# A change to a kernel

A Trainium2 kernel in Tile for eight cores. Each change is traced through the code before it is run; then its result is given, and at the end why.

## The inputs

From the reference program:

~~~python
kernel_name = 'mk_xattn_ffn_d1_seqx_r4_3fc444'
~~~

The reference program's inputs, by name, type and shape, before any split over the cores:

~~~text
x: bfloat16 [128, 128, 256]
ctx_1024: bfloat16 [128, 128, 256]
L0_xattn_Wq: bfloat16 [256, 256]
L0_xattn_Wk: bfloat16 [256, 256]
L0_xattn_Wv: bfloat16 [256, 256]
L0_xattn_lambda_q1: bfloat16 [8]
L0_xattn_lambda_q2: bfloat16 [8]
L0_xattn_lambda_k1: bfloat16 [8]
L0_xattn_lambda_k2: bfloat16 [8]
L0_ffn_gate_w: bfloat16 [16, 256]
L0_ffn_w_gate: bfloat16 [16, 256, 128]
L0_ffn_w_up: bfloat16 [16, 256, 128]
L0_ffn_w_down: bfloat16 [16, 128, 256]
L0_ffn_ws_gate: bfloat16 [256, 128]
L0_ffn_ws_up: bfloat16 [256, 128]
L0_ffn_ws_down: bfloat16 [128, 256]
~~~

## The kernel

This version passes the check below. Parts that the changes do not touch are left out, as marked.

~~~python
from collections import deque
import concourse.bass as bass
import concourse.tile as tile
from concourse import mybir
from concourse.replica_groups import CoreAddress, get_dma_mask_from_physical, logical_to_physical_core_id
BF = mybir.dt.bfloat16
F16 = mybir.dt.float16
F32 = mybir.dt.float32
U32 = mybir.dt.uint32
I32 = mybir.dt.int32
ACT = mybir.ActivationFunctionType
ALU = mybir.AluOpType
AX = mybir.AxisListType
P = 128
NB = 16
D = 256
NE = 16
GROUPS = [[2 * g, 2 * g + 1] for g in range(8)]
R_LO = 1e-30
CHUNKS = [list(range(0, 8)), list(range(8, 13)), list(range(13, 16))]
def input_shard_spec():
    s = ("core_a", "core_b", "hbm")
    return {"x": (s, None, None), "ctx_1024": (s, None, None)}
def to_rank0(arm):
    phys = logical_to_physical_core_id(arm.logical - arm.logical % 8, arm.pa.node_id)
    a = CoreAddress.from_physical(phys)
    return a.pnc, a.rid, get_dma_mask_from_physical(arm.pa.phys, phys)
def kernel(tc, ins, outs):
# ... lines 29 to 32 left out
    with ExitStack() as es:
        ET = mybir.EngineType
        es.enter_context(tc.manual_schedule(engines={ET.PE, ET.Activation, ET.DVE, ET.Pool}))
        cp = es.enter_context(tc.tile_pool(name="const", bufs=1))
        pp = es.enter_context(tc.tile_pool(name="persist", bufs=1))
        wk = es.enter_context(tc.tile_pool(name="work", bufs=2))
        es_att = ExitStack()
        dp = es.enter_context(tc.tile_pool(name="dram", bufs=1, space=bass.MemoryType.DRAM))
        ps_sc = es.enter_context(tc.tile_pool(name="ps_sc", bufs=3, space=bass.MemoryType.PSUM))
        ps_av = es.enter_context(tc.tile_pool(name="ps_av", bufs=2, space=bass.MemoryType.PSUM))
        ps_ms = es.enter_context(tc.tile_pool(name="ps_ms", bufs=3, space=bass.MemoryType.PSUM))
        ap_ = es_att.enter_context(tc.tile_pool(name="attn", bufs=1))
        wa = es_att.enter_context(tc.tile_pool(name="wattn", bufs=2))
        def ms(name, dt=F32, parts=P):
            return ps_ms.tile([parts, 512 if dt == F32 else 1024], dt, tag="ms", name=name)
        x_sb = pp.tile([P, NB, D], BF, name="x_sb")
        ctx_sb = ap_.tile([P, NB, D], BF, name="ctx_sb")
        wnat = {nm: ap_.tile([P, 2, D], BF, name="nat" + nm) for nm in ("Wq", "Wk", "Wv")}
        def ldx(gi, qx_, qc_):
            lo, hi = GROUPS[gi][0], GROUPS[gi][-1] + 1
            qx_.dma_start(x_sb[:, lo:hi, :], x_in[lo:hi].rearrange("b t d -> t b d"))
            qc_.dma_start(ctx_sb[:, lo:hi, :], ctx_in[lo:hi].rearrange("b t d -> t b d"))
        def ldw(nm, q):
            q.dma_start(wnat[nm][:], ins["L0_xattn_" + nm][:, :].rearrange("(c p) i -> p c i", p=P))
        ldx(0, nc.sync, nc.scalar)
        ldw("Wq", nc.sync)
        ldw("Wk", nc.scalar)
        ldw("Wv", nc.sync)
        lv = ap_.tile([P, 4, 8], BF, name="lv")
        for i, nm in enumerate(("lambda_q1", "lambda_k1", "lambda_q2", "lambda_k2")):
            nc.scalar.dma_start(lv[:, i, :], ins["L0_xattn_" + nm].rearrange("(o n) -> o n", o=1).to_broadcast([P, 8]))
        ldx(1, nc.sync, nc.sync)
        ldx(2, nc.sync, nc.sync)
        gnat = ap_.tile([NE, D], BF, name="gnat")
        nc.sync.dma_start(gnat[:], ins["L0_ffn_gate_w"][:, :])
        wgu = [cp.tile([P, NE + 1, 2, P], BF, name=f"wgu{z}") for z in range(2)]
        wd = cp.tile([P, NE + 1, D], BF, name="wd")
        ones = cp.tile([P, P], BF, name="ones")
        nc.vector.memset(ones[:], 1.0)
        onesh = cp.tile([P, P], F16, name="onesh")
        nc.vector.memset(onesh[:], 1.0)
        ident = cp.tile([P, P], BF, name="ident")
        nc.gpsimd.affine_select(ident[:], ones[:], pattern=[[1, P]], compare_op=ALU.is_equal, fill=0.0, base=0, channel_multiplier=-1)
        identh = cp.tile([P, P], F16, name="identh")
        nc.gpsimd.affine_select(identh[:], onesh[:], pattern=[[1, P]], compare_op=ALU.is_equal, fill=0.0, base=0, channel_multiplier=-1)
        mh = cp.tile([P, 4], F32, name="mh")
        nc.vector.memset(mh[:], -0.5)
        Va = ap_.tile([P, 8, NE, 17], BF, name="Va")
        nc.vector.memset(Va[:, :, :, 16:17], 1.0)
        Qx = [pp.tile([P, 8, 2, 256], BF, name=f"Qx{i}") for i in range(3)]
        nc.vector.memset(Qx[0][:], 0.0)
        nc.gpsimd.memset(Qx[1][:], 0.0)
        nc.vector.memset(Qx[2][:], 0.0)
        su = cp.tile([P, P], BF, name="su")
        lti = cp.tile([NE, NE], BF, name="lti")
        io = cp.tile([P, NE], F32, name="io")
        iot = cp.tile([NE, 40], F32, name="iot")
        zt = cp.tile([P, D], F16, name="zt")
        jm = cp.tile([P, 8], F32, name="jm")
        WT = {}
        def wtrans(nm):
            wt = cp.tile([P, 2, D], BF, name="T" + nm)
            pt = ms("ptw", BF)
            for kk in range(2):
                for c in range(2):
                    nc.tensor.transpose(pt[:, kk * D + c * P:kk * D + (c + 1) * P], wnat[nm][:, c, kk * P:(kk + 1) * P], ident[:])
            if nm == "Wv":
                nc.vector.tensor_copy(wt[:].rearrange("p k d -> p (k d)"), pt[:, 0:512])
            else:
                nc.scalar.copy(
                    wt[:].rearrange("p k (g i j) -> p (k g) i j", i=8, j=8),
                    pt[:, 0:512].rearrange("p (g j i) -> p g i j", i=8, j=8))
            WT[nm] = wt
        def late_setup():
            nc.vector.memset(zt[:], 0.0)
            nc.gpsimd.affine_select(su[:], ones[:], pattern=[[1, P]], compare_op=ALU.is_gt, fill=0.0, base=0, channel_multiplier=-1)
            yield
            nc.gpsimd.affine_select(lti[:], ones[0:NE, 0:NE], pattern=[[1, NE]], compare_op=ALU.is_ge, fill=0.0, base=0, channel_multiplier=-1)
            nc.gpsimd.iota(io[:], pattern=[[1, NE]], base=0, channel_multiplier=0, allow_small_or_imprecise_dtypes=True)
            nc.gpsimd.iota(iot[:], pattern=[[P, 40]], base=0, channel_multiplier=0, allow_small_or_imprecise_dtypes=True)
            nc.vector.reduce_sum(jm[:], ident[:].rearrange("p (a j) -> p j a", j=8), axis=AX.X)
            yield
        def late_loads():
            for gi in range(3, len(GROUPS)):
                ldx(gi, nc.sync, nc.sync)
                yield from rest(3)
            for h in range(2):
                for z, nm in ((0, "w_gate"), (1, "w_up")):
                    yield from rest(3)
                    nc.sync.dma_start(wgu[z][:, 8 * h:8 * h + 8, :, :].rearrange("p e c m -> p e (c m)"), ins["L0_ffn_" + nm][8 * h:8 * h + 8].rearrange("e (p c) m -> p e (c m)", c=2))
                yield from rest(3)
                nc.sync.dma_start(wd[:, 8 * h:8 * h + 8, :], ins["L0_ffn_w_down"][8 * h:8 * h + 8].rearrange("e m h -> m e h"))
            yield from rest(2)
            nc.sync.dma_start(wgu[0][:, NE, :, :].rearrange("p c m -> p (c m)"), ins["L0_ffn_ws_gate"][:, :].rearrange("(p c) m -> p (c m)", c=2))
            nc.sync.dma_start(wgu[1][:, NE, :, :].rearrange("p c m -> p (c m)"), ins["L0_ffn_ws_up"][:, :].rearrange("(p c) m -> p (c m)", c=2))
            nc.sync.dma_start(wd[:, NE, :], ins["L0_ffn_ws_down"][:, :])
            for c2 in range(2):
                for q in range(0, TMs[c2], 8):
                    yield from rest(3)
                    n = min(8, TMs[c2] - q)
                    nc.sync.dma_start(xsd[c2][P * q:P * (q + n), :].rearrange("(p s) d -> p s d", p=P), zt[:].unsqueeze(1).to_broadcast([P, n, D]))
        x1 = pp.tile([P, NB, D], F32, name="x1")
        xn2 = pp.tile([P, NB, D], F16, name="xn2")
        xn2T = pp.tile([P, 2, NB * P], F16, name="xn2T")
        ob = xn2[:].bitcast(BF)
        st1 = pp.tile([P, NB, 6], F32, name="st1")
        mv1 = pp.tile([P, NB, 2], F32, name="mv1")
        ve1 = pp.tile([P, NB], F32, name="ve1")
        nm1 = pp.tile([P, NB], F32, name="nm1")
        nm2 = pp.tile([P, NB], F32, name="nm2")
        rs1 = pp.tile([P, NB], F32, name="rs1")
        st2 = pp.tile([P, NB, 6], F32, name="st2")
        mv2 = pp.tile([P, NB, 2], F32, name="mv2")
        ve2 = pp.tile([P, NB], F32, name="ve2")
        rs2 = pp.tile([P, NB], F32, name="rs2")
        Rall = pp.tile([P, NB, 32], F32, name="Rall")
        lamn = cp.tile([P, 1], F32, name="lamn")
        gwT = cp.tile([P, 2, NE], BF, name="gwT")
        def small_setup():
            lp = ap_.tile([P, 2, 8], F32, name="lp")
            nc.vector.tensor_mul(lp[:, 0, :], lv[:, 0, :], lv[:, 1, :])
            nc.vector.tensor_mul(lp[:, 1, :], lv[:, 2, :], lv[:, 3, :])
            ls = ap_.tile([P, 2], F32, name="ls")
            nc.vector.reduce_sum(ls[:], lp[:], axis=AX.X)
            le = ap_.tile([P, 2], F32, name="le")
            nc.scalar.activation(le[:], ls[:], ACT.Exp)
            nc.vector.tensor_sub(lamn[:], le[:, 1:2], le[:, 0:1])
            nc.vector.tensor_scalar(lamn[:], lamn[:], -0.8, None, ALU.add)
            yield
            pt = ms("ptg", BF)
            for kk in range(2):
                nc.tensor.transpose(pt[:, kk * NE:(kk + 1) * NE], gnat[:].rearrange("p (d two) -> p two d", two=2)[:, kk, :], ident[0:NE, 0:NE])
            nc.vector.tensor_copy(gwT[:], pt[:, 0:2 * NE].rearrange("p (k e) -> p k e", k=2))
            yield
        G = {}
        live = [0]
        done = [-1]
        tail = [False]
        def acq(n=1):
            while live[0] + n > 3:
                yield
            live[0] += n
        def rel(n=1):
            live[0] -= n
        slots = {"t": 2, "c": 4}
        def take(k):
            while slots[k] == 0:
                yield
            slots[k] -= 1
        def rest(n):
            for _ in range(n):
                yield
        def prep(gi):
            grp = GROUPS[gi]
            n = len(grp)
            b0 = grp[0]
            gs = slice(b0, b0 + n)
            for b in grp:
                nc.vector.bn_stats(st1[:, b, :], x_sb[:, b, :])
                nc.vector.bn_aggr(mv1[:, b, :], st1[:, b, :])
                yield
            nc.vector.tensor_scalar(ve1[:, gs], mv1[:, gs, 1], 1e-5, None, ALU.add)
            nc.gpsimd.tensor_tensor(rs1[:, gs], ve1[:, gs], mh[:, 0:n], ALU.pow)
            yield
            xT = wa.tile([P, 2, n * P], F16, tag="xT", name="xT")
            cT = wa.tile([P, 2, n * P], BF, tag="cT", name="cT")
# ... lines 199 to 210 left out
            for b in grp:
                xn = wa.tile([P, D], F16, bufs=4, name="xn")
# ... lines 213 to 228 left out
            QT = wa.tile([P, 2, n * P], BF, tag="QT", name="QT")
            KT = wa.tile([P, 2, n * P], BF, bufs=3, tag="KT", name="KT")
# ... lines 231 to 257 left out
        def scores(b, c, rr):
            qx, KT, bi = G[b]
            if c == 0 and rr == 0:
                cur[b] = (wa.tile([P, 32, P], BF, name="E"), wa.tile([P, 32, 16], F32, name="A"))
            E = cur[b][0]
            scs = []
            for r in range(2):
                sc = ps_sc.tile([P, 512], F32, tag="sc", name="sc")
                scs.append((r, sc))
                lo = 64 * r
                nc.tensor.matmul(
                    sc[:].rearrange("p (j t) -> p j t", j=4),
                    KT[lo:lo + 64, c, bi * P:(bi + 1) * P],
                    qx[lo:lo + 64, 4 * rr:4 * rr + 4, c, bi * P:(bi + 1) * P],
                    start=True, stop=True)
            for r, sc in scs:
                s0 = c * 16 + r * 8 + rr * 4
                nc.scalar.activation(E[:, s0:s0 + 4, :], sc[:].rearrange("p (j t) -> p j t", t=P), ACT.Exp, scale=0.35355339059327373)
        avt = {}
        def avs(b, c, rr):
            E, A = cur[b]
            va = Va[:, b % 8]
            if rr == 0:
                avt[b, c] = ps_av.tile([P, 16, 17], F32, tag="av", name="av")
            av = avt[b, c]
            for s in [*range(4 * rr, 4 * rr + 4), *range(8 + 4 * rr, 12 + 4 * rr)]:
                nc.tensor.matmul(av[:, s, :], E[:, c * 16 + s, :], va[:, c * 8 + s // 2, :], start=True, stop=True)
        def norm(b, c):
            A = cur[b][1]
            av = avt.pop((b, c))
            cs = slice(c * 16, c * 16 + 16)
            nc.vector.reciprocal(Rall[:, b, cs], av[:, :, 16])
            nc.vector.tensor_tensor(A[:, cs, :], av[:, :, 0:16], Rall[:, b, cs].unsqueeze(2).to_broadcast([P, 16, 16]), ALU.mult)
        posted = [-1]
        def post(b):
            A = cur.pop(b)[1]
            Av = A[:].rearrange("p (h two) d -> p h two d", two=2)
            yield
            t1 = wa.tile([P, 16, 16], F32, name="t1")
            nc.vector.scalar_tensor_tensor(t1[:], Av[:, :, 1, :], lamn[:, 0:1], Av[:, :, 0, :], ALU.mult, ALU.add)
            yield
            (nc.vector if tail[0] else nc.gpsimd).tensor_tensor(x1[:, b, :], t1[:].rearrange("p h d -> p (h d)"), x_sb[:, b, :], ALU.add)
            yield
            yield
            nc.vector.bn_stats(st2[:, b, :], x1[:, b, :])
            nc.vector.bn_aggr(mv2[:, b, :], st2[:, b, :])
            nc.vector.tensor_scalar(ve2[:, b:b + 1], mv2[:, b, 1:2], 1e-5, None, ALU.add)
            yield
            nc.gpsimd.tensor_tensor(rs2[:, b:b + 1], ve2[:, b:b + 1], mh[:, 0:1], ALU.pow)
# ... lines 307 to 321 left out
        def slow_batch(i):
            one = lambda t: t[:, bass.ds(i, 1), :].rearrange("p a d -> p (a d)")
            sw = lambda shape, dt, name: wa.tile(shape, dt, bufs=1, name="slow_" + name)
# ... lines 325 to 345 left out
            A = wk.tile([P, 32, 16], F32, tag="sil", name="slow_A")
            for c in range(2):
                for r in range(4):
# ... lines 349 to 358 left out
                    df = wk.tile([P, 4, P], F32, tag="sila", bufs=1, name="slow_df")
# ... lines 360 to 393 left out
        def guard(ci):
# ... lines 395 to 398 left out
            R = Rall[:, b0:b0 + nb, :].rearrange("p b s -> p (b s)")
            gd = pp.tile([P, 4], F32, name=f"gd{ci}")
            okb = pp.tile([P, 1], BF, name=f"okb{ci}")
            nc.vector.tensor_reduce(gd[:, 0:1], R, axis=AX.X, op=ALU.min)
            nc.vector.tensor_reduce(gd[:, 1:2], R, axis=AX.X, op=ALU.max)
            nc.vector.tensor_scalar(gd[:, 2:3], gd[:, 0:1], R_LO, None, ALU.is_ge)
            nc.vector.tensor_scalar(gd[:, 3:4], gd[:, 1:2], 1e30, None, ALU.is_le)
            nc.vector.tensor_tensor(okb[:], gd[:, 2:3], gd[:, 3:4], ALU.mult)
            yield
            yield from acq()
            pf = ms("pf")
            nc.tensor.matmul(pf[0:1, 0:1], okb[:], ones[:, 0:1], start=True, stop=True)
            yield
            fl = pp.tile([1, 1], I32, name=f"fl{ci}")
            nc.vector.tensor_scalar(fl[:], pf[0:1, 0:1], 127.5, None, ALU.is_lt)
            rel()
            yield
            yield from acq(3)
            fv = nc.values_load(fl[0:1, 0:1], engines=[ET.PE, ET.Activation, ET.DVE, ET.Pool, ET.SP], min_val=0, max_val=1, skip_runtime_bounds_check_because="the result of a comparison is 0 or 1")
            with tc.If(fv > 0):
                with tc.For_i(b0, b0 + nb) as i:
                    slow_batch(i)
            rel(3)
            guarded.append(ci)
            yield
        guarded = []
        fin_b = set()
        def gate(ci):
            bs = CHUNKS[ci]
            nb = len(bs)
            L = pp.tile([P, nb, NE], F32, name=f"L{ci}")
            M8 = pp.tile([P, nb, 8], F32, name=f"M8{ci}")
            I8 = pp.tile([P, nb, 8], U32, name=f"I8{ci}")
            yield from guard(ci)
            yield from acq()
            pl = ms("pl")
            for i, b in enumerate(bs):
                for kk in range(2):
                    nc.tensor.matmul(pl[:, i * NE:(i + 1) * NE], xn2T[:, kk, b * P:(b + 1) * P], gwT[:, kk, :], start=(kk == 0), stop=(kk == 1))
            yield
            nc.vector.tensor_copy(L[:].rearrange("p b e -> p (b e)"), pl[:, 0:nb * NE])
            rel()
            for i in range(nb):
                nc.vector.max(M8[:, i, :], L[:, i, :])
                if i % 3 == 2:
                    yield
            for i in range(nb):
                nc.vector.max_index(I8[:, i, :], M8[:, i, :], L[:, i, :])
                if i % 3 == 2:
                    yield
            If = pp.tile([P, nb, 2], F32, name=f"If{ci}")
            nc.vector.tensor_copy(If[:], I8[:, :, 0:2])
            m1 = pp.tile([P, nb, NE], BF, name=f"m1{ci}")
            m2 = pp.tile([P, nb, NE], BF, name=f"m2{ci}")
            iob = io[:].unsqueeze(1).to_broadcast([P, nb, NE])
            for m, i in ((m1, 0), (m2, 1)):
                nc.vector.tensor_tensor(m[:], iob, If[:, :, i:i + 1].to_broadcast([P, nb, NE]), ALU.is_equal)
            G["m", ci] = (m1, m2)
            sg = pp.tile([P, nb, 2], F32, name=f"sg{ci}")
            G["w", ci] = sg
            G["M8", ci] = M8
            yield
        def weights(ci):
            sg, M8 = G["w", ci], G["M8", ci]
            nb = len(CHUNKS[ci])
            nc.vector.tensor_scalar(sg[:], M8[:, :, 0:2], -1.0, 80.0, ALU.mult, ALU.min)
            yield
            nc.scalar.activation(sg[:], sg[:], ACT.Exp)
            yield
            nc.vector.tensor_scalar(sg[:], sg[:], 1.0, None, ALU.add)
            nc.vector.reciprocal(sg[:], sg[:])
            sm = pp.tile([P, nb], F32, name=f"sm{ci}")
            nc.vector.tensor_tensor(sm[:], sg[:, :, 0], sg[:, :, 1], ALU.add)
            yield
            nc.vector.tensor_scalar(sm[:], sm[:], 1e-20, None, ALU.add)
            nc.vector.reciprocal(sm[:], sm[:])
            nc.vector.scalar_tensor_tensor(sg[:], sm[:].unsqueeze(2).to_broadcast([P, nb, 2]), 2.5, sg[:], ALU.mult, ALU.mult)
            yield
        def act_h(pg, pu, n, h):
            if tail[0]:
                s = wk.tile([P, 512], BF, tag="sil", name="sil")
                nc.scalar.activation(s[:, 0:n], pg, ACT.Silu)
                yield
                nc.vector.tensor_tensor(h, s[:, 0:n], pu, ALU.mult)
            else:
                s = wk.tile([P, 512], F32, tag="sil", name="th")
                nc.scalar.activation(s[:, 0:n], pg, ACT.Tanh, scale=0.5)
                yield
                a = wk.tile([P, 512], F32, tag="sila", bufs=1, name="sila")
                nc.vector.scalar_tensor_tensor(a[:, 0:n], s[:, 0:n], 1.0, pg, ALU.add, ALU.mult)
                nc.vector.scalar_tensor_tensor(h, a[:, 0:n], 0.5, pu, ALU.mult, ALU.mult)
        def shared(ci, hsh):
            bs = CHUNKS[ci]
            for i in range(0, len(bs), 4):
                n = min(4, len(bs) - i) * P
                t0 = bs[i] * P
                yield from acq(2)
                pg, pu = ms("pg"), ms("pu")
                for pz, z in ((pg, 0), (pu, 1)):
                    for kk in range(2):
                        nc.tensor.matmul(pz[:, 0:n], wgu[z][:, NE, kk, :], xn2T[:, kk, t0:t0 + n], start=(kk == 0), stop=(kk == 1))
                yield
                yield from act_h(pg[:, 0:n], pu[:, 0:n], n, hsh[:, i * P:i * P + n])
                rel(2)
                yield
        TMs = [2 * len(c) + 15 for c in CHUNKS[:2]]
        xsd, yd = [], []
        for ci in range(2):
            xsd.append(dp.tile([TMs[ci] * P, D], F16, name=f"xsd{ci}"))
            yd.append(dp.tile([TMs[ci] * P, D], BF, name=f"yd{ci}"))
        def par(gens, width):
            act = []
            gens = deque(gens)
            while gens or act:
                if gens and len(act) < width:
                    act.append(gens.popleft())
                for g in list(act):
                    if next(g, "end") == "end":
                        act.remove(g)
                yield
        def tiles(ci, t0, n, xs, et, yv):
            yield from take("t")
            yield from acq()
            pt = ms("pxs", F16)
            for i in range(n):
                for kk in range(2):
                    nc.tensor.transpose(pt[:, kk * 512 + i * P:kk * 512 + (i + 1) * P], xs[:, t0 % 8 + i, :].rearrange("p (d two) -> p two d", two=2)[:, kk, :], identh[:])
            yield
            xsT = wk.tile([P, 2, 512], F16, name="xsT")
            nc.vector.tensor_copy(xsT[:, :, 0:n * P], pt[:].rearrange("p (k t) -> p k t", k=2)[:, :, 0:n * P])
            rel()
            yield
            yield from acq(2)
            ev = []
            for i in range(n):
                ev.append(nc.values_load(et[0:1, t0 + i:t0 + i + 1], engines=[ET.PE], min_val=0, max_val=NE - 1, skip_runtime_bounds_check_because="clamped to 15 by the min above and a count of true comparisons is never negative"))
            pg, pu = ms("pg"), ms("pu")
            for pz, z in ((pg, 0), (pu, 1)):
                for i in range(n):
                    for kk in range(2):
                        nc.tensor.matmul(pz[:, i * P:(i + 1) * P], wgu[z][:, bass.ds(ev[i], 1), kk, :].rearrange("p a m -> p (a m)"), xsT[:, kk, i * P:(i + 1) * P], start=(kk == 0), stop=(kk == 1))
                yield
            h = wk.tile([P, 512], BF, name="h")
            yield from act_h(pg[:, 0:n * P], pu[:, 0:n * P], n * P, h[:, 0:n * P])
            rel(2)
            yield
            Y = wk.tile([P, 4, D], BF, name="Y")
            for i in range(0, n, 2):
                m = min(2, n - i)
                yield from acq()
                py = ms("py")
                for q in range(m):
                    nc.tensor.matmul(py[:, q * D:(q + 1) * D], h[:, (i + q) * P:(i + q + 1) * P], wd[:, bass.ds(ev[i + q], 1), :].rearrange("p a h -> p (a h)"), start=True, stop=True)
                yield
                nc.scalar.copy(Y[:, i:i + m, :], py[:, 0:m * D].rearrange("p (s d) -> p s d", d=D))
                rel()
            nc.sync.dma_start(yv[:, t0:t0 + n, :], Y[:, 0:n, :])
            slots["t"] += 1
            yield
        def comb(ci, i, b, slu, hsh):
            sg = G["w", ci]
            yield from take("c")
            Yg = wk.tile([P, 2, D], BF, bufs=4, name="Yg")
            dg = wk.tile([P, 2, P], BF, bufs=4, name="dg")
            for k in range(2):
                nc.gpsimd.indirect_dma_start(Yg[:, k, :], None, yd[ci][:], bass.IndirectOffsetOnAxis(slu[:, k, i:i + 1], 0))
                nc.vector.tensor_scalar(dg[:, k, :], ident[:], sg[:, i, k:k + 1], None, ALU.mult)
                yield
            yield from rest(3 if tail[0] else 6)
            yield from acq()
            po = ms("po")
            nc.tensor.matmul(po[:, 0:D], hsh[:, i * P:(i + 1) * P], wd[:, NE, :], start=True, stop=False)
            for k in range(2):
                nc.tensor.matmul(po[:, 0:D], dg[:, k, :], Yg[:, k, :], start=False, stop=(k == 1))
            yield
            nc.vector.tensor_tensor(ob[:, b, :], po[:, 0:D], x1[:, b, :], ALU.add)
            fin_b.add(b)
            slots["c"] += 1
            rel()
            yield
        def sparse(ci):
            bs = CHUNKS[ci]
            nb = len(bs)
            T = 2 * nb + 15
            yield from gate(ci)
            m1, m2 = G["m", ci]
            M = pp.tile([P, nb, NE], BF, name=f"M{ci}")
            nc.vector.tensor_tensor(M[:], m1[:], m2[:], ALU.add)
            yield
            yield from acq()
            pc = ms("pc", parts=NE)
            for i in range(nb):
                nc.tensor.matmul(pc[:, 0:P], M[:, i, :], ones[:], start=(i == 0), stop=(i == nb - 1))
            yield
            md = pp.tile([NE, P], I32, name=f"md{ci}")
            nc.vector.tensor_scalar(md[:], pc[:, 0:P], 127.0, None, ALU.add)
            rel()
            nc.vector.tensor_scalar(md[:], md[:], -128, None, ALU.bitwise_and)
            nt = pp.tile([NE, P], BF, name=f"nt{ci}")
            nc.vector.tensor_copy(nt[:], md[:])
            yield
            yield from acq(2)
            pr = ms("pr")
            nc.tensor.matmul(pr[:, 0:nb * NE], su[:], M[:].rearrange("p b e -> p (b e)"), start=True, stop=False)
            for i in range(nb - 1):
                nc.tensor.matmul(pr[:, (i + 1) * NE:nb * NE].rearrange("p (b e) -> p b e", e=NE), ones[:], M[:, i:i + 1, :].to_broadcast([P, nb - 1 - i, NE]), start=False, stop=False)
            nc.tensor.matmul(pr[:, 0:nb * NE].rearrange("p (b e) -> p b e", e=NE), nt[:], su[0:NE, 0:NE].unsqueeze(1).to_broadcast([NE, nb, NE]), start=False, stop=True)
            pcum = ms("pcum", parts=NE)
            nc.tensor.matmul(pcum[:, 0:T], lti[:], nt[:, 0:T], start=True, stop=True)
            yield
            prv = pr[:, 0:nb * NE].rearrange("p (b e) -> p b e", e=NE)
            sl = pp.tile([P, 2, nb], F32, name=f"sl{ci}")
            tmps = []
            for k, m in enumerate((m1, m2)):
                tmp = wk.tile([P, 8, NE], F32, name="tmp")
                nc.vector.tensor_tensor(tmp[:, 0:nb, :], m[:], prv, ALU.mult)
                tmps.append(tmp)
            cm = pp.tile([NE, T], BF, name=f"cm{ci}")
            nc.vector.tensor_tensor(cm[:], pcum[:, 0:T], iot[:, 0:T], ALU.is_le)
            rel(2)
            for k in range(2):
                nc.vector.reduce_sum(sl[:, k, :], tmps[k][:, 0:nb, :], axis=AX.X)
            slu = pp.tile([P, 2, nb], U32, name=f"slu{ci}")
            nc.vector.tensor_copy(slu[:], sl[:])
            yield
            yield from acq()
            pe = ms("pe")
            nc.tensor.matmul(pe[0:1, 0:T], ones[0:NE, 0:1], cm[:], start=True, stop=True)
            yield
            et = pp.tile([1, T], I32, name=f"et{ci}")
            nc.vector.tensor_scalar(et[:], pe[0:1, 0:T], 15.0, None, ALU.min)
            rel()
            hsh = pp.tile([P, nb * P], BF, name=f"hsh{ci}")
            def scat():
                sct = []
                for i, b in enumerate(bs):
                    for k in range(2):
                        ins_ = nc.gpsimd.indirect_dma_start(xsd[ci][:], bass.IndirectOffsetOnAxis(slu[:, k, i:i + 1], 0), xn2[:, b, :], None)
                        for o in sct:
                            tc.declare_no_dep(getattr(ins_, "ins", ins_), getattr(o, "ins", o), reason="every scatter of a chunk writes slots of its own")
                        sct.append(ins_)
                        yield
                        if not tail[0]:
                            yield
                yield from rest(3 if tail[0] else 6)
            def rest_of():
                yield from weights(ci)
                yield from shared(ci, hsh)
            yield from par([scat(), rest_of()], 2)
            xv = xsd[ci][0:T * P, :].rearrange("(s p) d -> p s d", p=P)
            xss = []
            for lo in range(0, T, 8):
                hi = min(T, lo + 8)
                xs = wk.tile([P, 8, D], F16, bufs=4, tag="xs", name="xs")
                nc.sync.dma_start(xs[:, 0:hi - lo, :], xv[:, lo:hi, :])
                xss.append(xs)
            yield from rest(3 if tail[0] else 6)
            yv = yd[ci][0:T * P, :].rearrange("(s p) d -> p s d", p=P)
            yield from par([tiles(ci, t0, min(4, T - t0), xss[t0 // 8], et, yv) for t0 in range(0, T, 4)], 2)
            yield from rest(3 if tail[0] else 6)
            yield from par([comb(ci, i, b, slu, hsh) for i, b in enumerate(bs)], 4)
        def dense(ci):
            bs = CHUNKS[ci]
            nb = len(bs)
            yield from gate(ci)
            yield from weights(ci)
            tail[0] = True
            m1, m2 = G["m", ci]
            sg = G["w", ci]
            route = pp.tile([P, nb, NE], BF, name="route")
            r2 = pp.tile([P, nb, NE], BF, name="r2")
            for m, k, d in ((m1, 0, route), (m2, 1, r2)):
                nc.vector.tensor_tensor(d[:], m[:], sg[:, :, k:k + 1].to_broadcast([P, nb, NE]), ALU.mult)
            nc.vector.tensor_tensor(route[:], route[:], r2[:], ALU.add)
            yield from acq()
            prt = ms("prt", BF, parts=NE)
            for i in range(nb):
                nc.tensor.transpose(prt[:, i * P:(i + 1) * P], route[:, i, :], ident[:])
            rT = pp.tile([NE, nb * P], BF, name="rT")
            nc.vector.tensor_copy(rT[:], prt[:, 0:nb * P])
            rel()
            rD = dp.tile([NE, nb * P], BF, name="rD")
            nc.sync.dma_start(rD[:], rT[:])
            N = nb * P
            rBs = [q[:].rearrange("p j c t -> p (j c t)")[:, 0:8 * N].rearrange("p (e t) -> p e t", e=8) for q in Qx[:2]]
            for hf in range(2):
                nc.sync.dma_start(rBs[hf], rD[8 * hf:8 * hf + 8, :].unsqueeze(0).to_broadcast([P, 8, N]))
            yield
            t0 = bs[0] * P
            pos = []
            def fin_down(e, h2):
                if e == NE:
                    for _ in range(2):
                        pos.append(ps_av.tile([P, 2, D], F32, tag="av", name="po"))
                for t in range(nb):
                    nc.tensor.matmul(pos[t // 2][:, t % 2, :], h2[:, t * P:(t + 1) * P], wd[:, e, :], start=(e == NE and t % 2 == 0), stop=(e == NE - 1 and (t % 2 == 1 or t == nb - 1)))
            pend = deque()
            for e in [NE, *range(NE)]:
                gu = [ps_sc.tile([P, 512], F32, tag="sc", name="gu") for _ in range(2)]
                for z in range(2):
                    for kk in range(2):
                        nc.tensor.matmul(gu[z][:, 0:N], wgu[z][:, e, kk, :], xn2T[:, kk, t0:t0 + N], start=(kk == 0), stop=(kk == 1))
                if len(pend) == 2:
                    fin_down(*pend.popleft())
                h2 = wk.tile([P, N], BF, bufs=3, name="h2")
                s = wk.tile([P, 512], BF, tag="sil", name="sil")
                nc.scalar.activation(s[:, 0:N], gu[0][:, 0:N], ACT.Silu)
                if e < NE:
                    nc.vector.tensor_tensor(h2[:], s[:, 0:N], gu[1][:, 0:N], ALU.mult)
                    nc.vector.tensor_tensor(h2[:], h2[:], rBs[e // 8][:, e % 8, :], ALU.mult)
                else:
                    nc.vector.tensor_tensor(h2[:], s[:, 0:N], gu[1][:, 0:N], ALU.mult)
                pend.append((e, h2))
                yield
            while pend:
                fin_down(*pend.popleft())
            for t, b in enumerate(bs):
                nc.vector.tensor_tensor(ob[:, b, :], pos[t // 2][:, t % 2, :], x1[:, b, :], ALU.add)
                fin_b.add(b)
        def run(g):
            for _ in g:
                pass
        posts, bg = [], []
        pgens = [prep(gi) for gi in range(1, len(GROUPS))]
        def rnd():
            for g in list(posts):
                if next(g, "end") == "end":
                    posts.remove(g)
            for g in pgens[:2]:
                if next(g, "end") == "end":
                    pgens.remove(g)
            for g in list(bg):
                if next(g, "end") == "end":
                    bg.remove(g)
        cur_g = [0]
        rn = [0]
        def dummy(n, src=None):
            for i in range(n):
                nc.tensor.matmul(warm[:, 0:P], ones[:], ones[:], start=True, stop=True)
# ... lines 738 to 743 left out
        for nm in ("Wq", "Wk", "Wv"):
# ... lines 745 to 753 left out
        for gi, grp in enumerate(GROUPS):
# ... lines 755 to 780 left out
        while 2 not in guarded:
            rnd()
        es_att.close()
        fin = es.enter_context(tc.tile_pool(name="fin", bufs=1))
# ... lines 785 to 787 left out
        evs = {b0: fin.tile([P, 8, nb, D], BF, name=f"ev{b0}")[:] for b0, nb in ((0, 8), (8, 5), (15, 1))}
        evs[13] = Qx[2][:].rearrange("p j c t -> p (j c t)").rearrange("p (r b d) -> p r b d", r=8, b=2)
        def send(k, cc):
            for arm in tc.SwitchCoreId([ET.Pool]):
                pid, rid, mask = to_rank0(arm)
                r = arm.logical % 8
                for b0, nb in pieces[k]:
                    cc.remote_dma(evs[b0][:, r].rearrange("p b d -> p (b d)"), ob[:, b0:b0 + nb, :].rearrange("p b d -> p (b d)"), remote_sem=cc.sems[k], pid=pid, routing_id=rid, dma_engine_mask=mask)
                if r == 0:
                    cc.wait_inc(cc.sems[k], len(pieces[k]) * (4 * 16 + 4 * 8), acquire=[evs[b0] for b0, _ in pieces[k]])
            with tc.If(pid0 < 1):
                for b0, nb in pieces[k]:
                    for i in range(nb):
                        nc.sync.dma_start(ov[:, :, b0 + i, :], evs[b0][:, :, i, :])
# ... lines 802 to 809 left out
~~~

## The check

Each version is built for the chip and then run in the instruction-level simulator with its race detector on. The run must end, and the outputs must be finite and agree with the reference within bounds. A version can fail by a data race, a semaphore race, a deadlock, NaN or inf, wrong values, a read of memory that it has not written, or a refusal by the build. The simulator fills memory that was never written with NaN and refuses most reads of bytes that still belong to an earlier tile. Tile gives a tile its slot at its first write; tiles of one tag take their slots in the order in which the code first writes them, while other ready work may be reordered; a deadlock over slots is found when the kernel is built. The race detector takes semaphore waits and drains, with what follows from them, as order. Queue order serves between TensorE's matmuls and transposes, except in the row-tile case below; on another engine it does not order a compute instruction's write after an earlier compute instruction's read, whatever the distance. It also counts as data races, when nothing orders them, two engines on one PSUM bank and 32-partition quadrant, reads included; two matmuls from different row tiles of one tiling mode into one bank and quadrant; and two Pool instructions in which different Q7 cores both read or both write the same 16 partitions, the cores being counted from each operand's start partition. A wait on an engine's compute instruction covers its earlier compute instructions. Most reads of SBUF or PSUM bytes last written under another tensor's name are refused, padding included.

## Change 1, to the kernel above

~~~diff
--- before.py
+++ after.py
@@ -38,9 +38,9 @@
         wk = es.enter_context(tc.tile_pool(name="work", bufs=2))
         es_att = ExitStack()
         dp = es.enter_context(tc.tile_pool(name="dram", bufs=1, space=bass.MemoryType.DRAM))
-        ps_sc = es.enter_context(tc.tile_pool(name="ps_sc", bufs=3, space=bass.MemoryType.PSUM))
+        ps_sc = es.enter_context(tc.tile_pool(name="ps_sc", bufs=4, space=bass.MemoryType.PSUM))
         ps_av = es.enter_context(tc.tile_pool(name="ps_av", bufs=2, space=bass.MemoryType.PSUM))
-        ps_ms = es.enter_context(tc.tile_pool(name="ps_ms", bufs=3, space=bass.MemoryType.PSUM))
+        ps_ms = es.enter_context(tc.tile_pool(name="ps_ms", bufs=2, space=bass.MemoryType.PSUM))
         ap_ = es_att.enter_context(tc.tile_pool(name="attn", bufs=1))
         wa = es_att.enter_context(tc.tile_pool(name="wattn", bufs=2))
         def ms(name, dt=F32, parts=P):
@@ -67,6 +67,7 @@
         nc.sync.dma_start(gnat[:], ins["L0_ffn_gate_w"][:, :])
         wgu = [cp.tile([P, NE + 1, 2, P], BF, name=f"wgu{z}") for z in range(2)]
         wd = cp.tile([P, NE + 1, D], BF, name="wd")
+        wd_warm = wnat["Wq"][:, 0, :]
         ones = cp.tile([P, P], BF, name="ones")
         nc.vector.memset(ones[:], 1.0)
         onesh = cp.tile([P, P], F16, name="onesh")
@@ -113,23 +114,32 @@
             nc.vector.reduce_sum(jm[:], ident[:].rearrange("p (a j) -> p j a", j=8), axis=AX.X)
             yield
         def late_loads():
+            hold = lambda ap: nc.gpsimd.memset(ap, 0.0)
             for gi in range(3, len(GROUPS)):
+                b0 = GROUPS[gi][0]
+                hold(x_sb[0:1, b0, 0:1])
+                hold(ctx_sb[0:1, b0, 0:1])
                 ldx(gi, nc.sync, nc.sync)
                 yield from rest(3)
             for h in range(2):
                 for z, nm in ((0, "w_gate"), (1, "w_up")):
                     yield from rest(3)
+                    hold(wgu[z][0:1, 8 * h, 0, 0:1])
                     nc.sync.dma_start(wgu[z][:, 8 * h:8 * h + 8, :, :].rearrange("p e c m -> p e (c m)"), ins["L0_ffn_" + nm][8 * h:8 * h + 8].rearrange("e (p c) m -> p e (c m)", c=2))
                 yield from rest(3)
+                hold(wd[0:1, 8 * h, 0:1])
                 nc.sync.dma_start(wd[:, 8 * h:8 * h + 8, :], ins["L0_ffn_w_down"][8 * h:8 * h + 8].rearrange("e m h -> m e h"))
             yield from rest(2)
+            for t in (wgu[0][0:1, NE, 0, 0:1], wgu[1][0:1, NE, 0, 0:1], wd[0:1, NE, 0:1]):
+                hold(t)
             nc.sync.dma_start(wgu[0][:, NE, :, :].rearrange("p c m -> p (c m)"), ins["L0_ffn_ws_gate"][:, :].rearrange("(p c) m -> p (c m)", c=2))
             nc.sync.dma_start(wgu[1][:, NE, :, :].rearrange("p c m -> p (c m)"), ins["L0_ffn_ws_up"][:, :].rearrange("(p c) m -> p (c m)", c=2))
             nc.sync.dma_start(wd[:, NE, :], ins["L0_ffn_ws_down"][:, :])
             for c2 in range(2):
                 for q in range(0, TMs[c2], 8):
-                    yield from rest(3)
+                    yield from rest(6)
                     n = min(8, TMs[c2] - q)
+                    hold(zt[0:1, 0:1])
                     nc.sync.dma_start(xsd[c2][P * q:P * (q + n), :].rearrange("(p s) d -> p s d", p=P), zt[:].unsqueeze(1).to_broadcast([P, n, D]))
         x1 = pp.tile([P, NB, D], F32, name="x1")
         xn2 = pp.tile([P, NB, D], F16, name="xn2")
@@ -169,16 +179,16 @@
         done = [-1]
         tail = [False]
         def acq(n=1):
-            while live[0] + n > 3:
+            while live[0] + n > 2:
                 yield
             live[0] += n
         def rel(n=1):
             live[0] -= n
-        slots = {"t": 2, "c": 4}
-        def take(k):
-            while slots[k] == 0:
-                yield
-            slots[k] -= 1
+        slots = {"t": 2, "c": 4, "g": 1, "sc": 4}
+        def take(k, n=1):
+            while slots[k] < n:
+                yield
+            slots[k] -= n
         def rest(n):
             for _ in range(n):
                 yield
@@ -278,13 +288,14 @@
             E, A = cur[b]
             va = Va[:, b % 8]
             if rr == 0:
-                avt[b, c] = ps_av.tile([P, 16, 17], F32, tag="av", name="av")
-            av = avt[b, c]
+                avt[b, c] = ps_av.tile([P, 512], F32, tag="av", name="av")
+            av = avt[b, c][:, 0:272].rearrange("p (s d) -> p s d", d=17)
             for s in [*range(4 * rr, 4 * rr + 4), *range(8 + 4 * rr, 12 + 4 * rr)]:
                 nc.tensor.matmul(av[:, s, :], E[:, c * 16 + s, :], va[:, c * 8 + s // 2, :], start=True, stop=True)
+            nc.tensor.matmul(avt[b, c][:, 272:512], ident[:], wd_warm[:, 0:240], start=True, stop=True)
         def norm(b, c):
             A = cur[b][1]
-            av = avt.pop((b, c))
+            av = avt.pop((b, c))[:, 0:272].rearrange("p (s d) -> p s d", d=17)
             cs = slice(c * 16, c * 16 + 16)
             nc.vector.reciprocal(Rall[:, b, cs], av[:, :, 16])
             nc.vector.tensor_tensor(A[:, cs, :], av[:, :, 0:16], Rall[:, b, cs].unsqueeze(2).to_broadcast([P, 16, 16]), ALU.mult)
@@ -413,15 +424,18 @@
             nc.vector.tensor_scalar(fl[:], pf[0:1, 0:1], 127.5, None, ALU.is_lt)
             rel()
             yield
-            yield from acq(3)
+            yield from take("g")
+            yield from acq(2)
             fv = nc.values_load(fl[0:1, 0:1], engines=[ET.PE, ET.Activation, ET.DVE, ET.Pool, ET.SP], min_val=0, max_val=1, skip_runtime_bounds_check_because="the result of a comparison is 0 or 1")
             with tc.If(fv > 0):
                 with tc.For_i(b0, b0 + nb) as i:
                     slow_batch(i)
-            rel(3)
+            rel(2)
+            slots["g"] += 1
             guarded.append(ci)
             yield
         guarded = []
+        tiled = []
         fin_b = set()
         def gate(ci):
             bs = CHUNKS[ci]
@@ -474,33 +488,48 @@
             nc.vector.reciprocal(sm[:], sm[:])
             nc.vector.scalar_tensor_tensor(sg[:], sm[:].unsqueeze(2).to_broadcast([P, nb, 2]), 2.5, sg[:], ALU.mult, ALU.mult)
             yield
-        def act_h(pg, pu, n, h):
+        def glu(mm, n, h):
             if tail[0]:
+                yield from take("sc", 2)
+                pg, pu = [ps_sc.tile([P, 512], F32, tag="sc", name=nm) for nm in ("pg", "pu")]
+                mm(0, pg)
+                mm(1, pu)
+                yield
                 s = wk.tile([P, 512], BF, tag="sil", name="sil")
-                nc.scalar.activation(s[:, 0:n], pg, ACT.Silu)
-                yield
-                nc.vector.tensor_tensor(h, s[:, 0:n], pu, ALU.mult)
+                nc.scalar.activation(s[:, 0:n], pg[:, 0:n], ACT.Silu)
+                yield
+                nc.vector.tensor_tensor(h, s[:, 0:n], pu[:, 0:n], ALU.mult)
+                slots["sc"] += 2
             else:
+                yield from take("g")
+                yield from acq()
+                pg = ms("pg")
+                mm(0, pg)
+                yield
                 s = wk.tile([P, 512], F32, tag="sil", name="th")
-                nc.scalar.activation(s[:, 0:n], pg, ACT.Tanh, scale=0.5)
+                nc.scalar.activation(s[:, 0:n], pg[:, 0:n], ACT.Tanh, scale=0.5)
                 yield
                 a = wk.tile([P, 512], F32, tag="sila", bufs=1, name="sila")
-                nc.vector.scalar_tensor_tensor(a[:, 0:n], s[:, 0:n], 1.0, pg, ALU.add, ALU.mult)
-                nc.vector.scalar_tensor_tensor(h, a[:, 0:n], 0.5, pu, ALU.mult, ALU.mult)
+                nc.vector.scalar_tensor_tensor(a[:, 0:n], s[:, 0:n], 1.0, pg[:, 0:n], ALU.add, ALU.mult)
+                rel()
+                yield
+                yield from acq()
+                pu = ms("pu")
+                mm(1, pu)
+                yield
+                nc.vector.scalar_tensor_tensor(h, a[:, 0:n], 0.5, pu[:, 0:n], ALU.mult, ALU.mult)
+                rel()
+                slots["g"] += 1
+            yield
         def shared(ci, hsh):
             bs = CHUNKS[ci]
             for i in range(0, len(bs), 4):
                 n = min(4, len(bs) - i) * P
                 t0 = bs[i] * P
-                yield from acq(2)
-                pg, pu = ms("pg"), ms("pu")
-                for pz, z in ((pg, 0), (pu, 1)):
+                def mm(z, pz):
                     for kk in range(2):
                         nc.tensor.matmul(pz[:, 0:n], wgu[z][:, NE, kk, :], xn2T[:, kk, t0:t0 + n], start=(kk == 0), stop=(kk == 1))
-                yield
-                yield from act_h(pg[:, 0:n], pu[:, 0:n], n, hsh[:, i * P:i * P + n])
-                rel(2)
-                yield
+                yield from glu(mm, n, hsh[:, i * P:i * P + n])
         TMs = [2 * len(c) + 15 for c in CHUNKS[:2]]
         xsd, yd = [], []
         for ci in range(2):
@@ -528,20 +557,16 @@
             nc.vector.tensor_copy(xsT[:, :, 0:n * P], pt[:].rearrange("p (k t) -> p k t", k=2)[:, :, 0:n * P])
             rel()
             yield
-            yield from acq(2)
             ev = []
-            for i in range(n):
-                ev.append(nc.values_load(et[0:1, t0 + i:t0 + i + 1], engines=[ET.PE], min_val=0, max_val=NE - 1, skip_runtime_bounds_check_because="clamped to 15 by the min above and a count of true comparisons is never negative"))
-            pg, pu = ms("pg"), ms("pu")
-            for pz, z in ((pg, 0), (pu, 1)):
+            h = wk.tile([P, 512], BF, name="h")
+            def mm(z, pz):
+                if not ev:
+                    for i in range(n):
+                        ev.append(nc.values_load(et[0:1, t0 + i:t0 + i + 1], engines=[ET.PE], min_val=0, max_val=NE - 1, skip_runtime_bounds_check_because="clamped to 15 by the min above and a count of true comparisons is never negative"))
                 for i in range(n):
                     for kk in range(2):
                         nc.tensor.matmul(pz[:, i * P:(i + 1) * P], wgu[z][:, bass.ds(ev[i], 1), kk, :].rearrange("p a m -> p (a m)"), xsT[:, kk, i * P:(i + 1) * P], start=(kk == 0), stop=(kk == 1))
-                yield
-            h = wk.tile([P, 512], BF, name="h")
-            yield from act_h(pg[:, 0:n * P], pu[:, 0:n * P], n * P, h[:, 0:n * P])
-            rel(2)
-            yield
+            yield from glu(mm, n * P, h[:, 0:n * P])
             Y = wk.tile([P, 4, D], BF, name="Y")
             for i in range(0, n, 2):
                 m = min(2, n - i)
@@ -597,14 +622,12 @@
             nt = pp.tile([NE, P], BF, name=f"nt{ci}")
             nc.vector.tensor_copy(nt[:], md[:])
             yield
-            yield from acq(2)
+            yield from acq()
             pr = ms("pr")
             nc.tensor.matmul(pr[:, 0:nb * NE], su[:], M[:].rearrange("p b e -> p (b e)"), start=True, stop=False)
             for i in range(nb - 1):
                 nc.tensor.matmul(pr[:, (i + 1) * NE:nb * NE].rearrange("p (b e) -> p b e", e=NE), ones[:], M[:, i:i + 1, :].to_broadcast([P, nb - 1 - i, NE]), start=False, stop=False)
             nc.tensor.matmul(pr[:, 0:nb * NE].rearrange("p (b e) -> p b e", e=NE), nt[:], su[0:NE, 0:NE].unsqueeze(1).to_broadcast([NE, nb, NE]), start=False, stop=True)
-            pcum = ms("pcum", parts=NE)
-            nc.tensor.matmul(pcum[:, 0:T], lti[:], nt[:, 0:T], start=True, stop=True)
             yield
             prv = pr[:, 0:nb * NE].rearrange("p (b e) -> p b e", e=NE)
             sl = pp.tile([P, 2, nb], F32, name=f"sl{ci}")
@@ -613,9 +636,15 @@
                 tmp = wk.tile([P, 8, NE], F32, name="tmp")
                 nc.vector.tensor_tensor(tmp[:, 0:nb, :], m[:], prv, ALU.mult)
                 tmps.append(tmp)
+            rel()
+            yield
+            yield from acq()
+            pcum = ms("pcum", parts=NE)
+            nc.tensor.matmul(pcum[:, 0:T], lti[:], nt[:, 0:T], start=True, stop=True)
+            yield
             cm = pp.tile([NE, T], BF, name=f"cm{ci}")
             nc.vector.tensor_tensor(cm[:], pcum[:, 0:T], iot[:, 0:T], ALU.is_le)
-            rel(2)
+            rel()
             for k in range(2):
                 nc.vector.reduce_sum(sl[:, k, :], tmps[k][:, 0:nb, :], axis=AX.X)
             slu = pp.tile([P, 2, nb], U32, name=f"slu{ci}")
@@ -653,8 +682,14 @@
                 nc.sync.dma_start(xs[:, 0:hi - lo, :], xv[:, lo:hi, :])
                 xss.append(xs)
             yield from rest(3 if tail[0] else 6)
+            while not tail[0]:
+                yield
+            if ci == 1:
+                while 0 not in tiled:
+                    yield
             yv = yd[ci][0:T * P, :].rearrange("(s p) d -> p s d", p=P)
             yield from par([tiles(ci, t0, min(4, T - t0), xss[t0 // 8], et, yv) for t0 in range(0, T, 4)], 2)
+            tiled.append(ci)
             yield from rest(3 if tail[0] else 6)
             yield from par([comb(ci, i, b, slu, hsh) for i, b in enumerate(bs)], 4)
         def dense(ci):
@@ -680,6 +715,8 @@
             rD = dp.tile([NE, nb * P], BF, name="rD")
             nc.sync.dma_start(rD[:], rT[:])
             N = nb * P
+            while 1 not in tiled:
+                yield
             rBs = [q[:].rearrange("p j c t -> p (j c t)")[:, 0:8 * N].rearrange("p (e t) -> p e t", e=8) for q in Qx[:2]]
             for hf in range(2):
                 nc.sync.dma_start(rBs[hf], rD[8 * hf:8 * hf + 8, :].unsqueeze(0).to_broadcast([P, 8, N]))
@@ -694,6 +731,7 @@
                     nc.tensor.matmul(pos[t // 2][:, t % 2, :], h2[:, t * P:(t + 1) * P], wd[:, e, :], start=(e == NE and t % 2 == 0), stop=(e == NE - 1 and (t % 2 == 1 or t == nb - 1)))
             pend = deque()
             for e in [NE, *range(NE)]:
+                yield from take("sc", 2)
                 gu = [ps_sc.tile([P, 512], F32, tag="sc", name="gu") for _ in range(2)]
                 for z in range(2):
                     for kk in range(2):
@@ -708,6 +746,7 @@
                     nc.vector.tensor_tensor(h2[:], h2[:], rBs[e // 8][:, e % 8, :], ALU.mult)
                 else:
                     nc.vector.tensor_tensor(h2[:], s[:, 0:N], gu[1][:, 0:N], ALU.mult)
+                slots["sc"] += 2
                 pend.append((e, h2))
                 yield
             while pend:
~~~

### Trace

1. The diff, in order.
 - `ps_sc` bufs 3 to 4, `ps_ms` 3 to 2; `ps_av` stays 2.
 - `wd_warm` names `wnat["Wq"][:, 0, :]`.
 - `hold` adds one-element Pool memsets before the late loads and zero fills. The fill spacing goes from `rest(3)` to `rest(6)`.
 - `acq` limit becomes 2; `slots` gains `"g": 1` and `"sc": 4`; `take` takes a count.
 - `av` becomes a [P, 512] F32 tile with one extra matmul into columns 272:512.
 - `guard` takes "g" and `acq(2)`.
 - `act_h` becomes `glu`, with `ps_sc` tiles in the tail and one `ms` tile at a time before it.
 - `shared` and `tiles` pass an `mm` closure.
 - `pr` and `pcum` are split in time.
 - `sparse` waits for `tail[0]` and for `0 not in tiled`; `dense` waits for `1 not in tiled` and takes "sc".

2. PSUM space. Banks are 4 + 2 + 2 = 8, which are the 8 banks of 2 KiB that the Trainium skill's PSUM page gives. An `av` of 512 F32 is 2048 bytes, one bank, and the pool padded the old 272-column tile to a bank anyway. It fits exactly.

3. The extra matmul. `avt[b, c][:, 272:512]` is 240 columns, and `wd_warm[:, 0:240]` supplies 240 of 256. Both operands are bf16 on 128 partitions. Who writes the bytes? `ldw("Wq", nc.sync)` fills all of `wnat["Wq"]` under its own name, and Tile tracks that. No printed line writes it again, and `es_att.close()` comes after `2 in guarded`, hence after the attention work. Does `start=True` destroy a group in the bank? It clears written-bits, not data, and every matmul of `avs` is a complete group with `start=True, stop=True`. The 272 useful columns stay. `norm` views only 0:272, so s = 15, d = 16 lands on column 271.

4. The memsets. `hold(x_sb[0:1, b0, 0:1])` precedes `ldx` of the same group, whose DMA rewrites that element. The same holds for `ctx_sb` and for the `wgu` and `wd` blocks at 0, 8 and NE. Each is a tracked write before write. `zt[0:1, 0:1]` receives 0.0, its existing value, after the earlier fill has read it; Tile orders that write after the DMA read. All are SBUF writes on Pool, legal. All start at partition 0, so the same Q7 core owns the touched partition.

5. Does slower filling put zeros over scattered rows? Counting yields in `late_loads`: five groups give 15, the weights 18, then 2, total 35. Chunk 0 fills then fall at 41, 47, 53, 59 and chunk 1 at 65, 71, 77, 83; formerly they ended at 59. A fill traced after a scatter would be ordered after it and erase rows. The start of `sparse` lies in omitted lines. `sparse` itself spends about twenty rounds in guard, gate, counts, `pr`, `pcum` and `pe` before `scat`. If each of the four score steps of a batch ran one round, batch 7 would end near round 32 and batch 12 near 52; adding the post and those twenty rounds would then give scatters near 62 and 82. The last chunk 1 fill covers only tile 24 of 25, seldom occupied. On that count the margin is thin, but the printed lines show no overwrite.

6. `ms` slots. Is any holder waiting on itself? `pr` is acquired, read by both `tmp` products, released, and only then is `pcum` acquired. `tmp` has two buffers, and both survive to the two `reduce_sum` calls. In `glu` before the tail, `pg` is read by Tanh and by `a`, then released; `pu` is acquired afterwards. A waiter for "g" holds no `ms` tile. A holder of "g" waits only for `ms` tiles, whose holders release within a few steps. `guard` released `pf` before `take("g")`. The `sila` buffer is single, and "g" covers it from write to last read, so `slow_batch` cannot meet a live one. The `ms` use inside `slow_batch` and `prep` is partly left out. `ptg` in `small_setup` is not counted by `acq`, and the rounds in which it runs are not printed.

7. `sc` slots in the tail. `scores` is over once guard(2) has run, and `tail[0]` is set later. `tiles` takes 2 of 4, so two glus may run, each with one `sil` buffer. `dense` takes 2, reads both tiles, adds 2 back before its yield. First trip e = NE, a middle e = 7 and the last e = 15 all return the count to 4. A pre-tail `th` could overlap two tail `sil` tiles, but its reader comes one step after its write, and a tail glu needs transposes and a copy first. That closes.

8. The new Python waits. `dense(2)` sets `tail` after gate and weights, which need neither sparse. `tiles(0)` then runs and appends 0, `tiles(1)` runs and appends 1, and `dense` continues. Its `prt` was released before the wait. No circle appears.

9. `xs` slots. T = 31 gives four `xs` tiles and T = 25 another four, with bufs=4. Chunk 1's loads wait for the transposes of `tiles(0)`. Those PE instructions need only chunk 0's tiles, `identh` and `pt`. SP is not in the `manual_schedule` set, so its ready DMAs (`Y` stores, `rD`) may go ahead. The order `0 not in tiled` keeps PE from meeting chunk 1's transposes first. If the chunk 1 loads were traced before guard(2)'s `If`, that block might matter; step 5's counts put them well after it.

10. Closures and shapes. `mm` in `shared` uses n and t0 of the current pass, consumed by `yield from` before the next. `tiles` loads `ev` once at the first `mm` and reuses it for `wd`. `h` is first written inside `glu`, at most two live under `slots["t"]`. `Qx` is overwritten as `rBs` only after the new wait, with Tile tracking the earlier reads.

11. Weighing. No printed fault is certain. The riskiest accesses are the later zero fills against the scatters, closed only by a round count, and the hidden `ms` demand under two buffers. The riskiest fully printed new access is the 272:512 matmul, closed by `start=True, stop=True` on every matmul of `avs`. The forecast is a pass, with a slot deadlock or wrong values as the remaining risks.

Verdict before the run: it passes the check (chance of passing: 66 in 100).

### Result

The version passed the check.

## Why change 1 passed

A near version deadlocked:

~~~text
concourse.bass_interp.DeadlockException: Deadlock detected!
Tile slow_df_3211 (needed by I-3149, BassTileConditionalBlock from kernel.py::429) is waiting for a slot of tag 'sila' of pool 'work' (bufs=1); all of that tag's slots are held by sila_3140.
If the tiles on a line above must be live at the same time, raise bufs= for their tag or give some of them another tag.
Core 0, ins I-3467, BassTilePoolBoundary (release boundary of pool wattn) from kernel.py::820 deadlocked waiting for instruction I-3314, InstTensorCopy from kernel.py::378 to complete in instruction I-3467
[cut]
~~~

From that version to this one:

~~~diff
--- before.py
+++ after.py
@@ -425,4 +425,5 @@
             rel()
             yield
+            yield from take("g")
             yield from acq(2)
             fv = nc.values_load(fl[0:1, 0:1], engines=[ET.PE, ET.Activation, ET.DVE, ET.Pool, ET.SP], min_val=0, max_val=1, skip_runtime_bounds_check_because="the result of a comparison is 0 or 1")
@@ -431,4 +432,5 @@
                     slow_batch(i)
             rel(2)
+            slots["g"] += 1
             guarded.append(ci)
             yield
~~~

The likeliest break was the single `sila` buffer (`bufs=1`), shared by `a` in `glu` and `slow_df` in `slow_batch`. Before the change, `act_h` ran between `acq(2)` and `rel(2)`, and `guard` asked `acq(3)` of a limit of 3. The guarded block could therefore not be traced while an `act_h` was open.

The new `glu` calls `rel()` after writing `a` and yields before it acquires `pu`. In that gap `live` can be 0 while `a` still awaits its last read, so `acq(2)` in `guard` can succeed there. What excludes this is the token: `glu` holds `"g"` from before `pg` until after `h` is written, and `guard` now does `yield from take("g")` first.

The near version lacks only the token in `guard`. Its message shows `slow_df_3211`, needed by the `BassTileConditionalBlock`, waiting for `sila` held by `sila_3140`. The block must have been traced inside that gap, since `acq(2)` needs `live` at 0 and `glu` holds an `ms` slot at every other step between writing `a` and reading it: the read that frees `a` comes later in the code, behind a block that cannot start. The message gives the slot rule; the code gives the order. Tail `glu` calls skip `"g"` but use no `sila`, and `tail[0]` is set after `guard(2)`. The deadlock arises in the build, so no program reaches a chip.

The trace in hindsight. The forecast was right. Step 6 decided it: "g" covers `sila` "from write to last read", which for `guard` rests on the `take("g")` that the near version lacks.

Step 7 is false in "a tail glu needs transposes and a copy first": `shared` calls `glu` with matmuls only, so a tail `glu` may follow at once. This does no harm, since the DVE reader of each `sil` tile needs no later tile.

Step 5's counts hold: 15 + 18 + 2 = 35, fills at 41 to 59 and 65 to 83. Its scatter rounds, "near 62 and 82", rest on left-out lines and are a guess; 82 would even precede 83. The pass settles that doubt for the simulator's inputs, along with the hidden `ms` demand of step 6.

To carry over. When a change releases a counted PSUM slot midway through a helper, check which single-buffer SBUF tiles that count was also protecting, and whether a conditional block using the same tag can now be traced before their last read.
